# A change to a kernel

A Trainium2 kernel in raw Bass. Each change is traced through the code before it is run; then its result is given, and at the end why.

## The inputs

The reference program's inputs, by name, type and shape:

~~~text
x: float32 [3125, 128]
src: int32 [103125]
dst: int32 [103125]
edge_attr_32: float32 [103125, 32]
edge_attr_64: float32 [103125, 64]
edge_weight: float32 [103125]
L0_gnn_weight: float32 [128, 128]
L0_gnn_bias: float32 [128]
L1_gnn_rad_w0: float32 [64, 256]
L1_gnn_rad_b0: float32 [256]
L1_gnn_rad_w1: float32 [256, 128]
L1_gnn_rad_b1: float32 [128]
L1_gnn_sph_w0: float32 [32, 256]
L1_gnn_sph_b0: float32 [256]
L1_gnn_sph_w1: float32 [256, 128]
L1_gnn_sph_b1: float32 [128]
L1_gnn_wq: float32 [128, 128]
L1_gnn_wk: float32 [128, 128]
L1_gnn_wv: float32 [128, 128]
~~~

## The kernel

This version passes the check below. Parts that the changes do not touch are left out, as marked.

~~~python
from contextlib import ExitStack
import concourse.bass as bass
from concourse import mybir
P = 128
WIN = 42
PARTS = 3
DIGITS = 64
TILES = 4
GE = P * TILES
HEADS, HD = 8, 16
RAD, SPH, HID = 64, 32, 256
EPS = 1e-5
# ... lines 13 to 16 left out
CHUNK = 4
# ... lines 18 to 21 left out
SPANS = 3
SPAN_BATCHES = 12
# ... lines 24 to 26 left out
RING1 = 4
# ... lines 28 to 35 left out
class Step:
    def __init__(self, c, unroll=1, i=0, p=0, total=0):
        self.c, self.unroll, self.i, self.p, self.total = c, unroll, i, p, total
    @property
    def n(self):
        return self.i * self.unroll + self.c
    @property
    def tick(self):
        return self.p * self.total + self.n
    def before(self, k):
        return isinstance(self.n, int) and self.n < k
    def is_last(self, k=1):
        return isinstance(self.n, int) and self.n >= self.total - k
    def sub(self, r, j, total):
        return Step(self.c * r + j, self.unroll * r, self.i, self.p, total)
    def slot(self, k):
        return self.c % k
    def round(self, k):
        per_pass = (self.total - self.slot(k) + k - 1) // k
        return self.p * per_pass + self.turn(k)
    def turn(self, k):
        return self.i * (self.unroll // k) + self.c // k
    def __mul__(self, r):
        return self.sub(r, 0, self.total * r)
    def __add__(self, d):
        return Step(self.c + d, self.unroll, self.i, self.p, self.total)
    def __sub__(self, d):
        return self + (-d)
# ... lines 64 to 73 left out
def run_steps(eng, total, step, p=0, unroll=UNROLL, last=LAST):
# ... lines 75 to 77 left out
        step(Step(c, p=p, total=total))
# ... lines 79 to 82 left out
        step(Step(c, p=p, total=total))
# ... lines 84 to 87 left out
def build(nc, x, x_pad, src_idx, src_e, dst_e, dst_row, dst_first, cut_e, rad_t, sph_t, w_l0, b_l0, rad_w0, rad_b0,
          rad_w1, rad_b1, sph_w0, sph_b0, sph_w1, sph_b1, wq, wk, wv, out):
    N, D = x.shape
    NB = x_pad.shape[1]
    NP = NB * P
    G = dst_row.shape[0]
    COLS = G * TILES
    WINDOWS1, WINDOWS2 = -(-NP // NARROW), -(-NP // WIN)
    QROWS = PARTS * WIN
    PAIRS = G // 2
    UNITS = (PAIRS + 1) // 2
    COLS1 = UNITS * GATHERED + 1
    DENSE = COLS - COLS1
    COUNTED = DENSE // 2
# ... lines 102 to 104 left out
    PRODUCTS = -(-COUNTED // (SPANS * SPAN_BATCHES))
    assert 2 * SPANS * SPAN_BATCHES == 9 * CLOSE and PRODUCTS == (UNITS - 2) // CLOSE + 1
    OPEN = -(-(COUNTED - (PRODUCTS - 1) * SPANS * SPAN_BATCHES) // SPAN_BATCHES)
    CLEARS = (PRODUCTS - 1) * SPANS + OPEN
    MLPS2 = G - UNITS
    DEG_COLS = 18
    DEG_STEPS = -(-COLS // DEG_COLS)
# ... lines 112 to 114 left out
    XS_ACT = NB * 6 // 10, NB * 8 // 10, NB
    HI = NP // DIGITS
    with ExitStack() as ctx:
        def sb(name, shape, dt=F32):
            return ctx.enter_context(nc.sbuf_tensor(name, shape, dt))
# ... lines 120 to 122 left out
        def sem(name):
            return ctx.enter_context(nc.semaphore(name))
# ... lines 125 to 137 left out
        xs_hi = shared("xs_hi", [P, NB, D], F32R)
        late = sb("late", [P, 3 * 2 * GE + GE + 64])
# ... lines 140 to 145 left out
        w_sb = sb("w_sb", [P, 2, TILES * D])
        red = sb("red", [P, 2, TILES, HEADS])
        alpha = sb("alpha", [P, TILES, HEADS])
        rel0 = sb("rel0", [P, COLS])
# ... lines 150 to 152 left out
        relrow0 = sb("relrow0", [PAIRS, 2, GE])
        relrow = sb("relrow", [PAIRS, 2, GE], BF16)
        base_f = sb("base_f", [P, PAIRS])
        base_i = sb("base_i", [1, PAIRS], I32)
        base1_f = sb("base1_f", [P, UNITS])
        base1_i = sb("base1_i", [1, UNITS], I32)
        off = sb("off", [P, 1])
# ... lines 160 to 163 left out
        coff_i = sb("coff_i", [1, DENSE // 2], I32)
        span_f = sb("span_f", [1, PRODUCTS * SPANS])
        span_i = sb("span_i", [1, PRODUCTS * SPANS], I32)
        near = sb("near", [P, DENSE])
        hi8 = sb("hi8", [P, DENSE])
        key = sb("key", [P, DENSE])
        low_f = sb("low_f", [P, DENSE])
        iota_key = sb("iota_key", [P, KEYS], BF16)
        low_hot = sb("low_hot", [P, 2 * HOTS, LO], BF16)
        key_hot = sb("key_hot", [P, 2 * HOTS, KEYS], BF16)
        iota_win = sb("iota_win", [P, WIN])
        iota_part = sb("iota_part", [P, 1])
        iota_row = sb("iota_row", [1, WIN, PARTS])
# ... lines 177 to 182 stand in the diff
        w_l0_sb = sb("w_l0_sb", [P, D])
        b_l0_sb = sb("b_l0_sb", [P, D])
        wqkv = sb("wqkv", [P, 3 * D])
        w0_raw = sb("w0_raw", [P, 2, HID])
        w0_hi = sb("w0_hi", [P, 2, HID], F32R)
        w0_lo = sb("w0_lo", [P, 2, HID], F32R)
        b0 = sb("b0", [P, 4])
        w1 = sb("w1", [P, 4, D])
        b1_rows = sb("b1_rows", [2, D])
        table = sb("table", [P, 1])
        b1_full = sb("b1_full", [P, D])
        stats = sb("stats", [P, NB, 6])
        shift = sb("shift", [P, NB])
        meanvar = sb("meanvar", [P, NB, 2])
        rstd = sb("rstd", [P, NB])
        dst_f = sb("dst_f", [P, COLS])
# ... lines 199 to 202 left out
        def part_i(tile, at, n):
            return tile[:, at:at + n].bitcast(I32), at + n
        prod, to = part(late, 0, 2 * TILES * D)
        prod = prod.rearrange("p (k f) -> p k f", k=2)
        msg, to = part(late, to, 2 * TILES * D)
        msg = msg.rearrange("p (k t f) -> p k t f", k=2, t=TILES)
        relrow_sb, to = part_bf(late, to, 4 * GE)
        relrow_sb = relrow_sb.rearrange("p (k e) -> p k e", k=4)
        onehot_t, to = part_bf(late, to, 2 * GE)
        onehot_t = onehot_t.rearrange("p (k e) -> p k e", k=2)
        dst_ei, to = part_i(late, 0, COLS)
        half_i, to = part_i(late, to, 2 * DENSE)
        half_i = half_i.rearrange("p (k e) -> p k e", k=2)
        tile_i, to = part_i(late, to, COLS)
        dst_rowi, to = part_i(late, to, 2 * GE)
        dst_rowi = dst_rowi[0:PAIRS, :].rearrange("p (k e) -> p k e", k=2)
        base_bi, to = part_i(late, to, PAIRS)
        gath1 = [part(arena, at, 2 * TILES * D)[0]
                 for at in (0, 2 * TILES * D, 2 * (RING2 - 1) * TILES * D, 2 * (RING2 - 2) * TILES * D)]
        xs_sb, to = part(arena, 4 * TILES * D, NB * D)
        xs_sb = xs_sb.rearrange("p (b f) -> p b f", b=NB)
        check, to = part(arena, to, COLS + 2 * DENSE)
        src_i, to = part_i(arena, to, COLS)
        dig_i, _ = part_i(arena, 0, 2 * COLS)
        dig_i = dig_i.rearrange("p (k e) -> p k e", k=2)
        hi_hot, to = part_bf(arena, 0, 4 * HI * DEG_COLS)
        hi_hot = hi_hot.rearrange("p (k t a) -> p k t a", k=4, t=DEG_COLS)
        lo_hot, to = part_bf(arena, 4 * TILES * D, 4 * DIGITS * DEG_COLS)
        lo_hot = lo_hot.rearrange("p (k t a) -> p k t a", k=4, t=DEG_COLS)
        digits = hid[:, :, :, :].rearrange("p a b c -> p (a b c)")
        dig, to = part_bf(digits, 0, 4 * DEG_STEPS * DEG_COLS)
# ... lines 234 to 237 left out
        q_parts, to = part_bf(spare, 0, 4 * 3 * CHUNK * D)
        xs_lo = rounded[:, 4 * TILES * D:4 * TILES * D + NB * D].rearrange("p (b f) -> p b f", b=NB)
# ... lines 240 to 243 left out
        bank = [ctx.enter_context(nc.psum_tensor(f"bank{i}", [P, 512], F32)) for i in range(8)]
        hid1_ps, hid2_ps = bank[0:4], bank[0:3]
        w1_ps, w2_ps = bank[4:5], bank[3:5]
        count_ps = bank[5:7]
        sum1_ps = bank[7][:, 0:WIN]
        span_ps = bank[7][:, 3 * WIN:3 * WIN + SPANS * WIDE]
        q_ps = bank[5:7]
        sum2_ps = bank[7][:, 0:WIN]
        s_dst = sem("s_dst")
        s_dig = sem("s_dig")
        s_src = sem("s_src")
        s_wts = sem("s_wts")
        s_const = sem("s_const")
        s_part = sem("s_part")
        s_whi = sem("s_whi")
# ... lines 259 to 264 stand in the diff
        s_viol = sem("s_viol")
        s_hot = sem("s_hot")
        s_degmm = sem("s_degmm")
        s_degp = sem("s_degp")
        s_xsa = sem("s_xsa")
        s_xs = sem("s_xs")
        s_bias = sem("s_bias")
        s_biasc = sem("s_biasc")
        s_pass1 = sem("s_pass1")
# ... lines 274 to 279 left out
        s_zero = sem("s_zero")
        s_tile = sem("s_tile")
        s_idx1 = sems("s_idx1_", 4)
        s_gath1 = sems("s_gath1_", 2 * RING1)
        s_hot1 = sem("s_hot1")
        s_sum1 = sem("s_sum1")
        s_acc1 = sem("s_acc1")
# ... lines 287 to 310 left out
        s_rows = sem("s_rows")
# ... lines 312 to 316 left out
        mlp1, mlp2 = MlpSemaphores(sem, sems, 1, 2), MlpSemaphores(sem, sems, 2, 3)
# ... lines 318 to 360 left out
        def product(s):
            if s.is_last():
                return Step(PRODUCTS - 1, p=s.p, total=PRODUCTS)
            if s.c and s.c % CLOSE == 0:
                return Step(s.c // CLOSE - 1, s.unroll // CLOSE, s.i, s.p, PRODUCTS)
            return None
# ... lines 367 to 373 left out
        def _(sp):
# ... lines 375 to 441 left out
            with sp.Fori(0, n_pass1) as p:
# ... lines 443 to 451 left out
                for j in range(2):
                    head = Step(j, p=p + 1, total=UNITS)
# ... lines 454 to 490 left out
            for c in range(CHUNKS):
                n, rows = len(blocks(c)), slice(blocks(c)[0] * P, (blocks(c)[-1] + 1) * P)
# ... lines 493 to 495 left out
            for c in range(CHUNKS):
                n, rows = len(blocks(c)), slice(blocks(c)[0] * P, (blocks(c)[-1] + 1) * P)
# ... lines 498 to 548 left out
            with sp.Fori(0, n_pass2) as p:
                steps2(sp, sweep2, p)
                next_loads(p)
                sp.wait_ge(s_acc2, p * PAIRS + PAIRS)
# ... lines 553 to 565 left out
        def _(pool):
# ... lines 567 to 588 left out
            pool.wait_ge(s_cast, CAST.dst)
# ... lines 590 to 604 left out
            pool.wait_ge(s_cast, CAST.tile)
# ... lines 606 to 615 left out
            v = step(pool.tensor_tensor(coff[:, rest:DENSE], tile_f[:, rest:DENSE],
                                        tile_f[:, rest:rest + 1].to_broadcast([P, DENSE - rest]), ALU.subtract))
            step_wait(v)
            v = step(pool.tensor_scalar(check[:, COLS + COLS1:2 * COLS], coff[:, :], (WIDE - NARROW) / 2, None, ALU.subtract))
            assert v == SET.coff, v
            step(pool.tensor_copy(span_f[0:1, 0:whole], spans(tile_f)[0:1, :, 0]))
            v = step(pool.tensor_copy(span_f[0:1, whole:PRODUCTS * SPANS],
                                      tile_f[0:1, rest:rest + 1].to_broadcast([1, PRODUCTS * SPANS - whole])))
            assert v == SET.spans, v
            pool.wait_ge(s_whi, 1)
            v = step(pool.tensor_tensor(w0_lo[:, :, :], w0_raw[:, :, :], w0_hi[:, :, :].bitcast(F32), ALU.subtract))
            step_wait(v)
            for j in (1, 3):
                own = slice(j * SPH, (j + 1) * SPH)
# ... lines 630 to 635 stand in the diff
            def gather(pair, j, s_idx, s_gath, gath, table, width):
                k = pair.sub(2, j, 2 * pair.total).slot(len(s_gath))
                pool.sem_inc(s_go, 1)
                for t in range(TILES):
                    pool.indirect_dma_start(gath[:, k, t * width:(t + 1) * width], None, table,
                                            bass.IndirectOffsetOnAxis(ap=idx[:, pair.slot(4), j * TILES + t:j * TILES + t + 1], axis=0)
                                            ).then_inc(s_gath[k], 16)
            def sweep1(s):
# ... lines 644 to 649 stand in the diff
                                            bass.IndirectOffsetOnAxis(ap=idx[:, s.slot(4), t:t + 1], axis=0)
                                            ).then_inc(s_gath1[2 * s.slot(RING1) + t // TILES], 16)
            def sweep2(s):
                for pair in pairs2(s):
                    pool.wait_ge(s_idx2[pair.slot(4)], pair.round(4) * 16 + 16)
                    for j in range(2):
                        group = pair.sub(2, j, G)
                        if not group.before(RING2):
                            pool.wait_ge(s_msg, (group - RING2).tick + 1)
                        gather(pair, j, s_idx2, s_gath2, gath2, kv_d, 2 * D)
            def start_over(s_gath, done, s_again):
                pool.sem_inc(s_go, 1)
# ... lines 662 to 668 stand in the diff
                                     for b in range(RING1) for j in range(2)], s_again[0])
            for c in range(CHUNKS):
                own = nodes[:, blocks(c)[0]:blocks(c)[-1] + 1, :]
                pool.tensor_tensor(own, own, b_l0_sb[:, :].unsqueeze(1).to_broadcast([P, len(blocks(c)), D]),
                                   ALU.add).then_inc(s_biased, 1)
# ... lines 674 to 676 left out
            with pool.Fori(0, n_pass2) as p:
                steps2(pool, sweep2, p)
                pool.wait_ge(s_acc2, p * PAIRS + PAIRS)
                start_over(s_gath2, [16 * TILES * ((G + RING2 - 1 - j) // RING2) for j in range(RING2)], s_again[1])
        @block.scalar
        def _(act):
            act.wait_ge(s_pre, PRE.digits)
            act.activation(dig[:, 1, 0:COLS, :], dig_i[:, 1, :].unsqueeze(2).to_broadcast([P, COLS, 2]),
                           ACT.Copy).then_inc(s_dig, 1)
            act.wait_ge(s_dst, 48)
            act.activation(base_f[:, :], base_bi[:, :], ACT.Copy).then_inc(s_cast, 1)
            act.activation(base1_f[:, :], tile_i[:, 0:UNITS * GATHERED].rearrange("p (k t) -> p k t", t=GATHERED)[:, :, 0],
                           ACT.Copy).then_inc(s_cast, 1)
            act.activation(dst_f[:, :], dst_ei[:, :], ACT.Copy).then_inc(s_cast, 1)
            act.activation(tile_f[:, :].rearrange("p (k t) -> p k t", t=2),
                           tile_i[:, COLS1:COLS].rearrange("p (k t) -> p k t", t=2)[:, :, 0:1].to_broadcast([P, COUNTED, 2]),
                           ACT.Copy).then_inc(s_cast, 1)
            act.wait_ge(s_tile, 16)
            act.activation(relrow0[:, :, :], dst_rowi[:, :, :], ACT.Copy).then_inc(s_cast, 1)
            act.wait_ge(s_wts, WEIGHTS)
            act.activation(w0_hi[:, :, :], w0_raw[:, :, :], ACT.Copy).then_inc(s_whi, 1)
            act.activation(wqkv[:, 0:D], wqkv[:, 0:D], ACT.Copy, scale=1.0 / (HD ** 0.5 * AVG_NEIGHBORS)).then_inc(s_whi, 1)
            act.wait_ge(s_const, 6)
            act.activation(count[:, :], ones[:, 0:1].to_broadcast([P, SPANS * NB * WIDE]), ACT.Copy, scale=0.0).then_inc(s_fill, 1)
            act.activation(acc[:, :], ones[:, 0:1].to_broadcast([P, NP + WIDE]), ACT.Copy, scale=0.0).then_inc(s_fill, 1)
            act.wait_ge(s_pre, PRE.deg)
            act.activation(dinv[:, :], dinv[:, :], ACT.Sqrt).then_inc(s_degp, 1)
            act.wait_ge(s_pre, PRE.dinv)
            for b in range(XS_ACT[0], NB):
                act.activation(xs_sb[:, b, :], nodes[:, b, :], ACT.Copy, scale=dinv[:, b:b + 1]).then_inc(s_xsa, 1)
            xs_rows = xs_d.rearrange("(b p) f -> p b f", p=P)
            for j in range(2):
                act.wait_ge(s_pre, PRE.xs + j)
                act.dma_start(xs_rows[:, XS_DVE[j]:XS_DVE[j + 1], :],
                              xs_sb[:, XS_DVE[j]:XS_DVE[j + 1], :]).then_inc(s_xs, 16)
# ... lines 712 to 725 stand in the diff
            act.activation(b1_full[:, :], bank[4][:, 0:D], ACT.Copy).then_inc(s_biasc, 1)
            act.wait_ge(s_biasc, 1)
            def seed_bias(w_ps, mlp):
                act.activation(w_ps.rearrange("p (t f) -> p t f", t=TILES),
                               b1_full[:, :].unsqueeze(1).to_broadcast([P, TILES, D]), ACT.Copy).then_inc(mlp.s_seed, 1)
            def split_hi(s, mlp):
                k = s.slot(mlp.ring)
                act.wait_ge(mlp.s_x[k], (s.round(mlp.ring) + 1) * 48)
                if not s.before(2):
                    act.wait_ge(mlp.s_l1, ((s - 2).tick + 1) * 4)
                act.activation(xsplit[0:RAD, s.slot(2), :, :], xraw[:, k, :, :], ACT.Copy).then_inc(mlp.s_hi, 1)
            def silu(s, mlp):
                hid_ps = hid1_ps if mlp is mlp1 else hid2_ps
                for c in range(4):
                    act.wait_ge(mlp.s_l1, s.tick * 4 + c + 1)
                    if c == 0 and not s.before(2):
                        act.wait_ge(mlp.s_w, (s - 2).tick + 1)
                    act.activation(hid[:, s.slot(2), c, :], hid_ps[s.sub(4, c, 4 * s.total).slot(len(hid_ps))][:, :], ACT.Silu,
                                   bias=b0[:, c:c + 1]).then_inc(mlp.s_silu, 1)
            def activate(s, mlp):
# ... lines 746 to 751 stand in the diff
                if not s.is_last():
                    silu(s + 1, mlp)
            def sweep1(s):
                activate(s, mlp1)
                clear_counts(s)
                act.wait_ge(mlp1.s_w, s.tick + 1)
                if not s.before(2):
                    act.wait_ge(s_wstore[s.slot(2)], ((s - 2).round(2) + 1) * 16)
                act.activation(w_sb[:, s.slot(2), :], w1_ps[0][:, :], ACT.Copy).then_inc(s_wcopy, 1)
                if not s.is_last():
# ... lines 762 to 770 stand in the diff
                steps1(sweep1, p)
                for j in range(2):
                    act.wait_ge(s_wstore[j], (p + 1) * 16 * ((UNITS + 1 - j) // 2))
                act.wait_ge(s_acc1, p * UNITS + UNITS)
            def root(c, s_var, s_std):
# ... lines 776 to 783 left out
            def copy_transposes(c):
# ... lines 785 to 787 left out
                act.activation(acc[:, own], bank[2 + c % 2][:, cols], ACT.Copy).then_inc(s_trc, 1)
            def q_hi(c):
# ... lines 790 to 793 left out
                act.activation(q_parts[:, c % 4, 0, cols], bank[4 + c % 2][:, cols], ACT.Copy).then_inc(s_hi, 1)
            def q_mid(c):
                cols = slice(0, len(blocks(c)) * D)
                act.wait_ge(s_rest, c + 1)
                act.activation(q_parts[:, c % 4, 1, cols], q_rest[:, c % 2, cols], ACT.Copy).then_inc(s_mid, 1)
            def copy_kv(c):
                if c >= 4:
                    act.wait_ge(s_kvt[c % 4], c // 4 * 16)
                for b in blocks(c)[::2]:
                    n = min(2, NB - b)
                    act.wait_ge(s_proj, b + n)
                    act.activation(kv_out[:, c % 4, b % CHUNK:b % CHUNK + n, :].rearrange("p b f -> p (b f)"),
                                   bank[6 + b // 2 % 2][:, 0:n * 2 * D], ACT.Copy).then_inc(s_projc, 1)
# ... lines 807 to 836 left out
            with act.Fori(0, n_pass2) as p:
                steps2(act, sweep2, p)
                act.wait_ge(s_acc2, p * PAIRS + PAIRS)
# ... lines 840 to 846 left out
        def _(pe):
# ... lines 848 to 862 left out
            pe.wait_ge(s_pre, PRE.viol)
            pe.matmul(bank[0][:, 0:1], ones[:, :], small[:, 2:3], start=True, stop=True).then_inc(s_viol, 1)
            pe.wait_ge(s_pre, PRE.passes)
            n_pass1, n_pass2 = passes(pe, 1), passes(pe, 2)
# ... lines 867 to 873 stand in the diff
                if 0 in chunks:
                    pe.wait_ge(mlp.s_lo, s.tick + 1)
                for c in chunks:
                    if not s.before(1) or c >= k:
                        pe.wait_ge(mlp.s_silu, s.tick * 4 + c + 1 - k)
                    to = hid_ps[s.sub(4, c, 4 * s.total).slot(k)][:, :]
                    m, cols = c // 2, slice((c % 2) * P, (c % 2) * P + P)
                    mm = pe.matmul(to, w0_hi[:, m, cols], xsplit[:, b, m, :], start=True, stop=(m == 1))
                    if m == 0:
                        mm = pe.matmul(to, w0_lo[:, m, cols], xsplit[:, b, m, :], start=False, stop=True)
                    mm.then_inc(mlp.s_l1, 1)
            def layer2(s, mlp, w_ps, chunks=range(4)):
                b = s.slot(2)
                seeded = 1 if mlp is mlp1 else 2
                if 0 in chunks:
                    if s.before(seeded):
                        pe.matmul(w_ps[:, :], ones[0:2, :], b1_wide, start=True, stop=False, skip_group_check=True)
                    else:
                        earlier = Step(s.c - seeded, s.unroll, s.i, s.p, s.total - seeded)
                        pe.wait_ge(mlp.s_seed, earlier.tick + 1)
                for c in chunks:
                    pe.wait_ge(mlp.s_silu, s.tick * 4 + c + 1)
                    for t in range(TILES):
                        mm = pe.matmul(w_ps[:, t * D:(t + 1) * D], hid[:, b, c, t * P:(t + 1) * P], w1[:, c, :],
                                       start=False, stop=(c == 3), skip_group_check=True)
                if 3 in chunks:
                    mm.then_inc(mlp.s_w, 1)
            def add_tile(rows, b, k, n):
                return pe.matmul(bank[7][:, 0:3 * WIN], rows, onehot[:, b, k:k + 3, :].rearrange("p t n -> p (t n)"),
                                 start=(k == 0), stop=(k == n - 1), skip_group_check=True)
            def sum1(s):
                b, rows = s.slot(2), gath1[s.slot(RING1)]
# ... lines 906 to 912 stand in the diff
                    for t in range(j * TILES, min(j * TILES + TILES, tiles1(s))):
                        mm = add_tile(rows[:, t * D:(t + 1) * D], b, t, tiles1(s))
                mm.then_inc(s_sum1, 1)
            def count_batch(batch):
                pe.wait_ge(s_batch, batch.tick + 1)
                if not batch.before(2):
                    pe.wait_ge(s_add, (batch - 2).tick + 1)
                at_tile = 2 * batch.slot(HOTS)
                for t in range(2):
# ... lines 922 to 929 stand in the diff
                                       stop=(h == NB - 1 and xs is xs_lo), skip_group_check=True)
                mm.then_inc(s_span, 1)
            def sweep1(s):
# ... lines 933 to 949 stand in the diff
                    count_batch(batch)
                layer2(s, mlp1, w1_ps[0], range(2, 4))
                for batch in own[3:]:
                    count_batch(batch)
            with pe.Fori(0, n_pass1) as p:
                steps1(sweep1, p)
                pe.wait_ge(s_acc1, p * UNITS + UNITS)
                pe.wait_ge(s_again[0], p + 1)
                pe.wait_ge(s_wide, (p * PRODUCTS + PRODUCTS) * SPANS)
                pe.wait_ge(s_wcopy, p * UNITS + UNITS)
# ... lines 960 to 975 left out
            def project_kv(c):
                pe.wait_ge(s_trc, c + 1)
                for b in blocks(c):
                    if b >= 4 and b % 2 == 0:
                        pe.wait_ge(s_projc, b // 2 - 1)
                    to = b % 2 * 2 * D
# ... lines 982 to 1002 left out
            pe.wait_ge(s_projc, (NB + 1) // 2)
            pe.wait_ge(s_rest, CHUNKS)
            def expand_q(g):
# ... lines 1006 to 1011 left out
                for t in range(TILES):
                    to, edges = q_ps[j][:, t * D:(t + 1) * D], slice(t * P, (t + 1) * P)
# ... lines 1014 to 1073 left out
        def _(dve):
            done = [0]
            def pre(ins):
                done[0] += 1
                ins.then_inc(s_pre, 1)
                return done[0]
            def pre_wait(v):
                dve.wait_ge(s_pre, v)
            def pair_bcast(row):
                return row.unsqueeze(2).to_broadcast([P, PAIRS, 2 * TILES])
            def by_pair(t):
                return t.rearrange("p (g t) -> p g t", t=2 * TILES)
# ... lines 1086 to 1090 left out
            pre_wait(v)
            v = pre(dve.tensor_copy(dig[:, 0, 0:COLS, :], dig_i[:, 0, :].unsqueeze(2).to_broadcast([P, COLS, 2])))
            pre_wait(v)
            dve.wait_ge(s_dig, 1)
            def hots(s):
# ... lines 1096 to 1098 left out
                for j, (hot, w) in enumerate(((lo_hot, DIGITS), (hi_hot, HI))):
# ... lines 1100 to 1102 left out
                    last = dve.tensor_tensor(hot[:, b, :, :].rearrange("p t (a k) -> p t a k", k=2), digits, values,
                                             ALU.is_equal)
                last.then_inc(s_hot, 1)
# ... lines 1106 to 1111 left out
            pre_wait(v)
            v = pre(dve.tensor_tensor(deg[:, :], deg[:, :], deg_odd[:, :], ALU.add))
            pre_wait(v)
# ... lines 1115 to 1118 left out
            pre_wait(v)
# ... lines 1120 to 1123 left out
            pre_wait(v)
# ... lines 1125 to 1136 left out
            pre_wait(v)
            v = pre(dve.tensor_scalar(small[:, 0:1], small[:, 0:1], WIN / 2 - 0.25, None, ALU.is_gt))
            pre_wait(v)
            v = pre(dve.scalar_tensor_tensor(out=small[:, 1:2], in0=small[:, 1:2], scalar=NARROW / 2 - 0.25,
                                             in1=small[:, 0:1], op0=ALU.is_gt, op1=ALU.add))
            pre_wait(v)
# ... lines 1143 to 1150 left out
            pre_wait(v)
# ... lines 1152 to 1157 left out
            dve.wait_ge(s_cast, CAST.rows)
            v1 = pre(dve.tensor_scalar(base1_f[:, :], base1_f[:, :], small[:, 3:4], None, ALU.mult))
            pre(dve.tensor_scalar(span_f[:, :], span_f[:, :], small[0:1, 3:4], None, ALU.mult))
            pre(dve.tensor_scalar(coff_i[:, :], coff[0:1, :].rearrange("p (k t) -> p k t", t=2)[:, :, 0], small[0:1, 3:4], None, ALU.mult))
            pre(dve.tensor_scalar(small[:, 5:6], small[:, 3:4], float(WIN - NARROW), float(NARROW), ALU.mult, ALU.add))
            v_t = pre(dve.tensor_scalar(tile_f[:, :], tile_f[:, :], small[:, 3:4], None, ALU.mult))
            pre_wait(v1)
            most = UNITS * GATHERED
            pre(dve.tensor_tensor(rel1[:, 0:most].rearrange("p (g t) -> p g t", t=GATHERED),
                                  dst_f[:, 0:most].rearrange("p (g t) -> p g t", t=GATHERED),
                                  base1_f[:, :].unsqueeze(2).to_broadcast([P, UNITS, GATHERED]), ALU.subtract))
# ... lines 1169 to 1181 stand in the diff
                own = slice(0, COLS1)
                dve.tensor_scalar(base1_i[:, :], base1_f[0:1, :], off[0:1, 0:1], None, ALU.add).then_inc(s_pass1, 1)
                dve.tensor_scalar(span_i[:, :], span_f[:, :], off[0:1, 0:1], None, ALU.add).then_inc(s_pass1, 1)
                dve.tensor_scalar(rel[:, own], rel1[:, :], off[:, 0:1], None, ALU.subtract).then_inc(s_pass1, 1)
                dve.tensor_scalar(key[:, :], near[:, :], off[:, 0:1], float(KEY0), ALU.subtract, ALU.subtract).then_inc(s_pass1, 1)
                dve.wait_ge(s_pass1, p * PASS1 + 4)
                dve.tensor_scalar(check[:, own], rel[:, own], small[:, 5:6], 1024.0, ALU.is_ge, ALU.mult).then_inc(s_pass1, 1)
                dve.tensor_scalar(check[:, COLS:COLS + DENSE], key[:, :], float(NARROW - KEY0), 1024.0, ALU.is_ge, ALU.mult).then_inc(s_pass1, 1)
                dve.tensor_scalar(check[:, COLS + DENSE:COLS + 2 * DENSE], key[:, :], float(-KEY0), -1024.0, ALU.is_lt,
                                  ALU.mult).then_inc(s_pass1, 1)
                dve.tensor_scalar(off[:, :], off[:, :], float(NARROW), None, ALU.add).then_inc(s_pass1, 1)
                dve.tensor_tensor(key[:, :], key[:, :], hi8[:, :], ALU.add).then_inc(s_pass1, 1)
                dve.wait_ge(s_pass1, p * PASS1 + 9)
                dve.tensor_tensor(rel[:, own], rel[:, own], check[:, own], ALU.add).then_inc(s_pass1, 1)
                dve.tensor_tensor(key[:, :], key[:, :], check[:, COLS:COLS + DENSE], ALU.add).then_inc(s_pass1, 1)
                dve.wait_ge(s_pass1, p * PASS1 + 11)
                dve.tensor_tensor(key[:, :], key[:, :], check[:, COLS + DENSE:COLS + 2 * DENSE], ALU.add).then_inc(s_pass1, 1)
                dve.wait_ge(s_pass1, p * PASS1 + PASS1)
            def next_rows():
                dve.tensor_scalar(relrow[:, :, :], relrow0[:, :, :], off[0:PAIRS, 0:1], float(PARTS),
                                  ALU.subtract, ALU.mult).then_inc(s_rows, 1)
            def start_pass2(p):
                dve.tensor_scalar(base_i[:, :], base_f[0:1, :], off[0:1, 0:1], None, ALU.add).then_inc(s_pass2, 1)
                dve.tensor_scalar(rel[:, :], rel0[:, :], off[:, 0:1], None, ALU.subtract).then_inc(s_pass2, 1)
                dve.wait_ge(s_pass2, p * PASS2 + 2)
                dve.tensor_scalar(off[:, :], off[:, :], float(WIN), None, ALU.add).then_inc(s_pass2, 1)
# ... lines 1208 to 1212 left out
            def split_lo(s, mlp):
                dve.wait_ge(mlp.s_hi, s.tick + 1)
                k, b = s.slot(mlp.ring), s.slot(2)
                for m in range(2):
                    for half in (slice(0, GE // 2), slice(GE // 2, GE)):
                        last = dve.tensor_tensor(xsplit[RAD:P, b, m, half], xraw[:, k, m, half],
                                                 xsplit[0:RAD, b, m, half].bitcast(F32), ALU.subtract)
                last.then_inc(mlp.s_lo, 1)
            def load(row, first, n, most):
                _, values = nc.values_load_multi_w_load_instructions(
                    row[0:1, ds(first, n)], engines=[mybir.EngineType.DVE], min_val=0, max_val=most,
                    skip_runtime_bounds_check_because="the rows hold node numbers and offsets checked against the width")
                return values
            def add_window(base, width, ps, s_sum, value, s_acc, tick):
                dve.wait_ge(s_sum, value)
                here = acc[:, ds(base, width)]
                dve.tensor_tensor(here, here, ps, ALU.add).then_inc(s_acc, 1)
            def hots(batch):
                at_tile = 2 * batch.slot(HOTS)
                for t in range(2):
                    col = batch.n * 2 + t
                    dve.tensor_scalar(low_hot[:, at_tile + t, :], iota_key[:, KEY0:KEY0 + LO], low_f[:, ds(col, 1)], None, ALU.is_equal)
                    last = dve.tensor_scalar(key_hot[:, at_tile + t, :], iota_key[:, :], key[:, ds(col, 1)], None, ALU.is_equal)
                last.then_inc(s_batch, 1)
            def more_hots(batch):
                if not batch.is_last(HOTS):
                    dve.wait_ge(s_count, batch.tick + 1)
                    hots(batch + HOTS)
            def add_counts(batch, offset):
                span = span_of(batch)
                dve.wait_ge(s_count, batch.tick + 1)
                if not batch.before(1):
                    dve.wait_ge(s_add, batch.tick)
                if batch.c % SPAN_BATCHES == 0 and not span.before(SPANS):
                    dve.wait_ge(s_zero, span.p * CLEARS + span.c - SPANS + 1)
# ... lines 1248 to 1259 stand in the diff
                offsets = []
                def next_offset():
                    if len(offsets) < len(own):
                        offsets.extend(load(coff_i, own[len(offsets)].n, 1, WIDE - NARROW))
                def batch(j):
# ... lines 1265 to 1269 left out
                if product(s):
                    span_bases = load(span_i, (product(s) * SPANS).n, SPANS, NP - 1)
                    if own:
# ... lines 1273 to 1275 left out
                        dve.wait_ge(s_sum1, s.tick)
                        one_hot(s + 1, GATHERED, tiles1(s + 1)).then_inc(s_hot1, 1)
                    dve.wait_ge(s_acc1, s.tick)
# ... lines 1279 to 1283 left out
                else:
                    batch(0)
                    batch(1)
                    if not s.is_last(2):
                        split_lo(s + 2, mlp1)
                batch(2)
                if not product(s):
                    if not s.before(1):
                        dve.wait_ge(s_sum1, s.tick)
                    one_hot(s + 1, GATHERED, tiles1(s + 1)).then_inc(s_hot1, 1)
                if not s.before(1):
                    dve.wait_ge(s_acc1, s.tick)
                if product(s):
                    dve.wait_ge(s_wide, (product(s).tick + 1) * SPANS)
# ... lines 1298 to 1303 stand in the diff
                        dve.wait_ge(s_wide, k.tick * SPANS + j)
                    add_window(bases[j], WIDE, span_ps[:, j * WIDE:(j + 1) * WIDE], s_span, k.tick + 1, s_wide, k.tick)
# ... lines 1306 to 1324 stand in the diff
                    if b in own:
                        rows[b] = row(b)
                    if b - 1 in own:
                        dve.wait_ge(s_row, rows_done(b - 1))
                        dve.bn_stats(stats[:, b - 1, :], rows[b - 1]).then_inc(s_bn, 1)
# ... lines 1330 to 1332 left out
            def variance(c, s_mv, s_var):
                own = slice(blocks(c)[0], blocks(c)[-1] + 1)
                dve.wait_ge(s_mv, own.stop)
                dve.tensor_scalar(rstd[:, own], meanvar[:, own, 1], EPS, None, ALU.add).then_inc(s_var, 1)
# ... lines 1337 to 1340 left out
            def layer0_row(b):
# ... lines 1342 to 1345 left out
                dve.scalar_tensor_tensor(out=nodes[:, b, :], in0=bank[b // CHUNK % 2][:, at:at + D],
                                         scalar=dinv[:, b:b + 1], in1=nodes[:, b, :],
                                         op0=ALU.mult, op1=ALU.add).then_inc(s_row, 1)
                return nodes[:, b, :]
            def scale_and_shift(c, s_std, s_inv, s_shift):
# ... lines 1351 to 1353 left out
                dve.scalar_tensor_tensor(out=shift[:, own], in0=meanvar[:, own, 0], scalar=-1.0, in1=rstd[:, own],
                                         op0=ALU.mult, op1=ALU.mult).then_inc(s_shift, 1)
            def rest_of_q(c):
# ... lines 1357 to 1360 left out
                dve.tensor_tensor(q_rest[:, c % 2, cols], bank[4 + c % 2][:, cols], q_parts[:, c % 4, 0, cols],
                                  ALU.subtract).then_inc(s_rest, 1)
            def low_of_q(c):
                cols = slice(0, len(blocks(c)) * D)
                dve.wait_ge(s_mid, c + 1)
                dve.tensor_tensor(q_parts[:, c % 4, 2, cols], q_rest[:, c % 2, cols], q_parts[:, c % 4, 1, cols],
                                  ALU.subtract).then_inc(s_lo, 1)
# ... lines 1368 to 1394 left out
            def times_k(g):
# ... lines 1396 to 1400 left out
                dve.tensor_tensor(prod[:, j, :].rearrange("p (t f) -> p t f", t=TILES), kv(g)[:, :, 0, :],
                                  q_ps[j][:, :].rearrange("p (t f) -> p t f", t=TILES), ALU.mult).then_inc(s_qk, 1)
            def times_w(g, s=None, m=None):
# ... lines 1404 to 1411 left out
                dve.tensor_tensor(prod[:, j, :], prod[:, j, :], w, ALU.mult).then_inc(s_qkw, 1)
# ... lines 1413 to 1439 left out
            def last_step2(s):
                g, m, pairs = s.sub(4, 0, G), mlps2(s), pairs2(s)
                bases = load(base_i, s.n * 2 - 1, 2, NP - 1)
# ... lines 1443 to 1459 left out
            def sweep2(s):
# ... lines 1461 to 1464 left out
                if s.before(1):
# ... lines 1466 to 1472 left out
                    bases = load(base_i, 0, 1, NP - 1)
                else:
                    bases = load(base_i, s.n * 2 - 1, 2, NP - 1)
# ... lines 1476 to 1514 left out
            with dve.Fori(0, n_pass2) as p:
                start_pass2(p)
                steps2(dve, sweep2, p)
                dve.wait_ge(s_acc2, p * PAIRS + PAIRS)
# ... lines 1519 to 1522 left out
                statistics(c, layer1_row, s_ftr, lambda b: b // CHUNK + 1, s_fbn, s_fmv)
                variance(c, s_fmv, s_fvar)
                if c >= 1:
                    scale_and_shift(c - 1, s_fstd, s_finv, s_fshift)
# ... lines 1527 to 1532 stand in the diff
    dinv = 11
    xs = 12
    viol = 19
    half = 21
# ... lines 1537 to 1543 left out
class CAST:
    dst = 3
    tile = 4
    rows = 5
    all = 7
# ... lines 1549 to 1590 left out
~~~

## The check

Each version is built for the chip and then run in the instruction-level simulator with its race detector on. The run must end, and the outputs must be finite and agree with the reference within bounds. A version can fail by a data race, a semaphore race, a deadlock, NaN or inf, wrong values, a read of memory that it has not written, or a refusal by the build. The simulator fills memory that was never written with NaN and refuses most reads of bytes that still belong to an earlier tile.

## Change 1, to the kernel above

~~~diff
--- before.py
+++ after.py
@@ -177,6 +177,7 @@
         ident = sb("ident", [P, P])
         ones = sb("ones", [P, P])
         small = sb("small", [P, 16])
+        minus = sb("minus", [P, 1])
         dinv = sb("dinv", [P, NB])
         deg = sb("deg", [P, NB])
         deg_odd = sb("deg_odd", [P, NB])
@@ -259,6 +260,9 @@
         s_cast = sem("s_cast")
         s_table = sem("s_table")
         s_split = sem("s_split")
+        s_round = sem("s_round")
+        s_minus = sem("s_minus")
+        s_early = sem("s_early")
         s_biased = sem("s_biased")
         s_pre = sem("s_pre")
         s_set = sem("s_set")
@@ -630,6 +634,9 @@
                 v = step(pool.tensor_tensor(w0_hi[own, 1, :], w0_raw[own, 1, :], w0_hi[own, 1, :].bitcast(F32), ALU.subtract))
             assert v == SET.w0, v
             step_wait(v)
+            pool.wait_ge(s_pre, PRE.xs + 1)
+            own = slice(0, XS_ACT[0])
+            pool.tensor_copy(xs_hi[:, own, :], xs_sb[:, own, :]).then_inc(s_round, 1)
             pool.wait_ge(s_pre, PRE.passes)
             n_pass1 = passes(pool, 1)
             pool.wait_ge(s_xs, 64)
@@ -644,6 +651,8 @@
                 pool.wait_ge(s_idx1[s.slot(4)], s.round(4) * 16 + 16)
                 if not s.before(RING1):
                     pool.wait_ge(s_sum1, (s - RING1).tick + 1)
+                if s.c == RING1 - 1:
+                    pool.wait_ge(s_pass1, s.p * PASS1 + PASS1)
                 pool.sem_inc(s_go, 1)
                 for t in range(tiles1(s)):
                     pool.indirect_dma_start(gath1[s.slot(RING1)][:, t * D:(t + 1) * D], None, xs_d,
@@ -662,7 +671,6 @@
                 pool.inc_swdge_sem(s_gath, done, mode="sub")
                 pool.sem_inc(s_again, 1)
             with pool.Fori(0, n_pass1) as p:
-                pool.wait_ge(s_pass1, p * PASS1 + PASS1)
                 steps1(sweep1, p)
                 pool.wait_ge(s_acc1, p * UNITS + UNITS)
                 start_over(s_gath1, [16 * (TILES - j) * len(range(b, UNITS, RING1)) + (16 if j and b == (UNITS - 1) % RING1 else 0)
@@ -712,14 +720,12 @@
                 act.wait_ge(s_xsa, XS_ACT[j + 1] - XS_ACT[0])
                 act.dma_start(xs_rows[:, XS_ACT[j]:XS_ACT[j + 1], :],
                               xs_sb[:, XS_ACT[j]:XS_ACT[j + 1], :]).then_inc(s_xs, 16)
+            act.wait_ge(s_xsa, NB - XS_ACT[0])
+            own = slice(XS_ACT[0], NB)
+            act.activation(xs_hi[:, own, :], xs_sb[:, own, :], ACT.Copy).then_inc(s_round, 1)
             act.wait_ge(s_pre, PRE.half)
             act.activation(low_f[:, :], half_i[:, 0, :], ACT.Copy).then_inc(s_cast, 1)
             act.activation(hi8[:, :], half_i[:, 1, :], ACT.Copy, scale=float(NARROW)).then_inc(s_cast, 1)
-            act.wait_ge(s_pre, PRE.xs + 1)
-            act.wait_ge(s_xsa, NB - XS_ACT[0])
-            act.wait_ge(s_cast, CAST.all)
-            act.activation(xs_hi[:, :, :], xs_sb, ACT.Copy).then_inc(s_table, 1)
-            act.activation(table[:, :], b0[:, 0:1], ACT.Silu).then_inc(s_table, 1)
             act.wait_ge(s_pre, PRE.passes)
             n_pass1 = passes(act, 1)
             act.wait_ge(s_bias, 1)
@@ -746,6 +752,8 @@
                 if s.before(1):
                     split_hi(s, mlp)
                     split_hi(s + 1, mlp)
+                    if mlp is mlp1:
+                        act.activation(table[:, :], b0[:, 0:1], ACT.Silu).then_inc(s_table, 1)
                     silu(s, mlp)
                 if not s.is_last(2):
                     split_hi(s + 2, mlp)
@@ -762,9 +770,11 @@
                     act.wait_ge(s_wcopy, s.tick + 1)
                     seed_bias(w1_ps[0][:, :], mlp1)
             def clear_counts(s):
-                for j in reversed(range(SPANS)):
-                    k = product(s - j) if s.c >= j else None
-                    if k and (j < OPEN or not k.is_last()):
+                for c in range(s.c - SPANS, s.c + 1):
+                    k = product(Step(c, p=s.p, total=UNITS)) if c > 0 else None
+                    for j in range(OPEN if k and k.is_last() else SPANS if k else 0):
+                        if min(c + j, max(c, UNITS - 2)) != s.c:
+                            continue
                         act.wait_ge(s_span, k.tick + 1)
                         act.activation(counts[:, j, :, :], counts[:, j, :, :].bitcast(F32), ACT.Copy, scale=0.0).then_inc(s_zero, 1)
             with act.Fori(0, n_pass1) as p:
@@ -867,7 +877,6 @@
             pe.wait_ge(s_whi, 2)
             pe.wait_ge(s_set, SET.w0)
             pe.wait_ge(s_biasc, 1)
-            pe.wait_ge(s_split, 1)
             def layer1(s, mlp, chunks=range(4)):
                 b, hid_ps = s.slot(2), hid1_ps if mlp is mlp1 else hid2_ps
                 k = len(hid_ps)
@@ -906,7 +915,7 @@
                 pe.wait_ge(s_hot1, s.tick + 1)
                 if not s.before(1):
                     pe.wait_ge(s_acc1, s.tick)
-                if product(s):
+                if product(s) and not s.is_last():
                     pe.wait_ge(s_wide, (product(s).tick + 1) * SPANS)
                 for j in range(2):
                     pe.wait_ge(s_gath1[2 * s.slot(RING1) + j], gathered1(s, j))
@@ -922,8 +931,9 @@
                     mm = pe.matmul(count_ps[batch.slot(2)][:, 0:KEYS], low_hot[:, at_tile + t, :],
                                    key_hot[:, at_tile + t, :], start=(t == 0), stop=(t == 1))
                 mm.then_inc(s_count, 1)
-            def sum_spans(added):
+            def sum_spans(added, p):
                 pe.wait_ge(s_add, added)
+                pe.wait_ge(s_split, p + 1)
                 for h in range(NB):
                     for xs in (xs_hi, xs_lo):
                         mm = pe.matmul(span_ps, xs[:, h, :], counts[:, :, h, :], start=(h == 0 and xs is xs_hi),
@@ -933,17 +943,28 @@
                 own = batches(s)
                 if s.before(1):
                     layer1(s, mlp1)
+                    layer1(s + 1, mlp1)
+                    layer2(s, mlp1, w1_ps[0])
+                    count_batch(own[0])
+                    count_batch(own[1])
+                    sum1(s)
+                    for batch in own[2:]:
+                        count_batch(batch)
+                    return
                 if s.is_last():
+                    layer2(s, mlp1, w1_ps[0], range(2))
+                    sum1(s)
+                    layer2(s, mlp1, w1_ps[0], range(2, 4))
+                    pe.wait_ge(s_acc1, s.tick + 1)
+                    pe.wait_ge(s_zero, s.p * CLEARS + CLEARS - OPEN)
+                    sum_spans((s.p + 1) * COUNTED, s.p)
+                    return
+                layer1(s + 1, mlp1)
+                count_batch(own[0])
+                if product(s):
                     pe.wait_ge(s_acc1, s.tick)
-                    pe.wait_ge(s_zero, s.p * CLEARS + CLEARS - OPEN)
-                    sum_spans((s.p + 1) * COUNTED)
-                else:
-                    layer1(s + 1, mlp1)
-                    count_batch(own[0])
-                    if product(s):
-                        pe.wait_ge(s_acc1, s.tick)
-                        sum_spans(own[0].tick)
-                    count_batch(own[1])
+                    sum_spans(own[0].tick, s.p)
+                count_batch(own[1])
                 layer2(s, mlp1, w1_ps[0], range(2))
                 sum1(s)
                 for batch in own[2:3]:
@@ -1169,13 +1190,8 @@
             pre(dve.tensor_tensor(rel1[:, most:COLS1], dst_f[:, most:COLS1], base1_f[:, UNITS - 1:UNITS], ALU.subtract))
             pre_wait(v_t)
             pre(dve.tensor_tensor(near[:, :], dst_f[:, COLS1:COLS], tile_f[:, :], ALU.subtract))
+            dve.memset(minus[:, :], -1.0).then_inc(s_minus, 1)
             v = pre(dve.memset(off[:, :], 0.0))
-            dve.wait_ge(s_xs, 64)
-            dve.wait_ge(s_table, 1)
-            for b in range(0, NB, 2):
-                own = slice(b, min(NB, b + 2))
-                last = dve.tensor_tensor(xs_lo[:, own, :], xs_sb[:, own, :], xs_hi[:, own, :].bitcast(F32), ALU.subtract)
-            last.then_inc(s_split, 1)
             pre_wait(v)
             n_pass1 = passes(dve, 1)
             def start_pass1(p):
@@ -1248,12 +1264,41 @@
                 here = counts[:, span.slot(SPANS), :, ds(offset, NARROW)]
                 dve.tensor_tensor(here, here.bitcast(F32), count_ps[batch.slot(2)][:, 0:KEYS].rearrange("p (h w) -> p h w", h=NB),
                                   ALU.add).then_inc(s_add, 1)
+            def low_xs(s):
+                if s.c == 1:
+                    dve.wait_ge(s_xs, 64)
+                    dve.wait_ge(s_round, 2)
+                    dve.wait_ge(s_minus, s.p + 1)
+                for b in range(2 * (s.c - 1), NB, 6):
+                    own = slice(b, min(NB, b + 2))
+                    last = dve.scalar_tensor_tensor(out=xs_lo[:, own, :], in0=xs_hi[:, own, :].bitcast(F32), scalar=minus[:, 0:1],
+                                                    in1=xs_sb[:, own, :], op0=ALU.mult, op1=ALU.add)
+                if s.c == 3:
+                    last.then_inc(s_split, 1)
+                    dve.wait_ge(s_split, s.p + 1)
+                    dve.memset(minus[:, :], 0.0).then_inc(s_minus, 1)
+            def rows_of_sweep2(p):
+                dve.tensor_scalar(base_f[:, :], base_f[:, :], small[:, 3:4], None, ALU.mult).then_inc(s_early, 1)
+                dve.tensor_scalar(small[0:PAIRS, 4:5], relrow0[:, 0, 0:1], small[0:PAIRS, 3:4], None, ALU.mult).then_inc(s_early, 1)
+                dve.wait_ge(s_early, p * EARLY + 2)
+                dve.tensor_tensor(by_pair(rel0[:, :]), by_pair(dst_f[:, :]), pair_bcast(base_f[:, :]), ALU.subtract).then_inc(s_early, 1)
+                dve.tensor_scalar(relrow0[:, :, :], relrow0[:, :, :], small[0:PAIRS, 4:5], None, ALU.subtract).then_inc(s_early, 1)
+                dve.wait_ge(s_early, p * EARLY + 4)
+                dve.tensor_scalar(relrow[:, :, :], relrow0[:, :, :], float(PARTS), None, ALU.mult).then_inc(s_early, 1)
+                dve.wait_ge(s_early, p * EARLY + 5)
             def sweep1(s):
                 own = batches(s)
+                if s.is_last():
+                    bases = load(base1_i, s.n, 1, NP - 1)
+                    span_bases = load(span_i, (product(s) * SPANS).n, SPANS, NP - 1)
+                    dve.wait_ge(s_acc1, s.tick)
+                    add_window(bases[0], WIN, sum1_ps, s_sum1, s.tick + 1, s_acc1, s.tick)
+                    rows_of_sweep2(s.p)
+                    dve.wait_ge(s_acc1, s.tick + 1)
+                    add_spans(product(s), span_bases)
+                    return
                 if s.before(1):
                     one_hot(s, GATHERED, tiles1(s)).then_inc(s_hot1, 1)
-                    split_lo(s, mlp1)
-                    split_lo(s + 1, mlp1)
                     for j in range(HOTS):
                         hots(own[0] + j)
                 bases = load(base1_i, s.n, 1, NP - 1)
@@ -1298,6 +1343,8 @@
                 add_window(bases[0], WIN, sum1_ps, s_sum1, s.tick + 1, s_acc1, s.tick)
                 for j in range(3, len(own)):
                     batch(j)
+                if 1 <= s.c <= 3:
+                    low_xs(s)
             def add_spans(k, bases):
                 for j in range(SPANS):
                     if j:
@@ -1306,19 +1353,15 @@
             dve.wait_ge(s_fill, 3)
             dve.wait_ge(s_cast, CAST.all)
             with dve.Fori(0, n_pass1) as p:
+                head = Step(0, p=p, total=UNITS)
+                split_lo(head, mlp1)
+                split_lo(head + 1, mlp1)
                 start_pass1(p)
                 steps1(sweep1, p)
                 dve.wait_ge(s_wide, (p * PRODUCTS + PRODUCTS) * SPANS)
                 dve.wait_ge(s_zero, p * CLEARS + CLEARS)
-            v_off = pre(dve.memset(off[:, :], 0.0))
-            v = pre(dve.tensor_scalar(base_f[:, :], base_f[:, :], small[:, 3:4], None, ALU.mult))
-            v_rb = pre(dve.tensor_scalar(small[0:PAIRS, 4:5], relrow0[:, 0, 0:1], small[0:PAIRS, 3:4], None, ALU.mult))
-            pre_wait(v)
-            pre(dve.tensor_tensor(by_pair(rel0[:, :]), by_pair(dst_f[:, :]), pair_bcast(base_f[:, :]), ALU.subtract))
-            pre_wait(v_rb)
-            v = pre(dve.tensor_scalar(relrow0[:, :, :], relrow0[:, :, :], small[0:PAIRS, 4:5], None, ALU.subtract))
-            pre_wait(v)
-            next_rows()
+            dve.memset(off[:, :], 0.0).then_inc(s_rows, 1)
+            dve.wait_ge(s_rows, 1)
             def statistics(c, row, s_row, rows_done, s_bn, s_mv):
                 own, rows = blocks(c), {}
                 for b in range(own[0], own[-1] + 3):
@@ -1527,6 +1570,7 @@
             scale_and_shift(CHUNKS - 1, s_fstd, s_finv, s_fshift)
 PASS1 = 12
 PASS2 = 3
+EARLY = 5
 class PRE:
     digits = 1
     deg = 9
~~~

### Trace

1. Hunks in order.
- New SBUF column `minus`; new semaphores `s_round`, `s_minus`, `s_early`.
- Pool copies blocks 0..XS_ACT[0] of `xs_hi`; ACT copies the rest, where one ACT instruction used to write it all.
- Pool's `s_pass1` wait moves from the pass head to `s.c == RING1 - 1`.
- The Silu into `table` moves into the pass; `clear_counts` is rewritten.
- PE loses its `s_split` wait before the loop; `sum_spans` gains one per pass; PE's first and last steps are reordered, on banks 0-7.
- DVE makes `xs_lo` in steps 1 to 3 (`low_xs`); the preparation of sweep 2 moves into the last step (`rows_of_sweep2`); `split_lo` moves ahead of `start_pass1`.

2. `xs_hi` writers. Pool waits `PRE.xs + 1`, the same value under which ACT stores the second DVE part, so blocks below XS_ACT[0] are ready. ACT waits `s_xsa >= NB - XS_ACT[0]`, all of its own blocks. The slices are disjoint and together cover NB. Pool has SBUF operands only, and it already writes the F32R tile `w0_lo`. What else `shared` places under `xs_hi` is left out, as is the reason for the removed `CAST.all` wait, so that stays open.

3. `low_xs`. `xs_lo` takes `rounded[:, 4 * TILES * D:...]`, at the offsets of `xs_sb` in `arena`. If `rounded` is the same memory, the operation is in place. Does running it every pass destroy the value? In pass 0 `minus` is -1, so out = xs - hi. At c == 3 DVE waits `s_split >= p + 1` and sets `minus` to 0. In pass 1 out = 0*hi + lo, which is lo again. The scheme is idempotent. `s_minus` is 1 after setup and 2 after pass 0; pass 1 waits for 2.
Coverage: c=1 takes b=0,6,..; c=2 takes 2,8,..; c=3 takes 4,10,.., in pairs, so every block once. Before the first overwrite, `s_xs` 64 ends the four stores out of `xs_sb` and `s_round` 2 ends both copies. Both tensor inputs span all partitions, so they start in one quadrant, and `minus` is a legal [P,1] scalar.

4. PE reading `xs_hi` and `xs_lo`. `pe.wait_ge(s_split, p + 1)` stands in `sum_spans`, and `s_split` follows `s_round`. The first product is at c = 8 (2*3*12 = 72 = 9*CLOSE gives CLOSE 8), after step 3. For the rewrite in pass 1 against PE's reads in pass 0, DVE ends the pass with `s_wide >= (p * PRODUCTS + PRODUCTS) * SPANS`, each increment of which follows `s_span`. Ordered.

5. Pool's late `s_pass1` wait. `start_pass1` writes `check`, which lies in `arena` after `xs_sb`. `gath1` slots 0 and 1 occupy words 0 to 4*TILES*D, below `xs_sb`. Slot 2 is the highest stretch listed, at 2*(RING2-1)*TILES*D, and slot 3 lies just under it. Can `check` reach slot 2? RING2, NB and COLS are left out, so it cannot be summed. Slot 3 is the lower of the two, and it is the one first used at c = 3, where the wait now stands; that agrees with a `check` that ends inside slot 3. In later passes, PE's reads of slots 0 to 2 are over by `pool.wait_ge(s_acc1, p * UNITS + UNITS)`.

6. `clear_counts`, with UNITS = 19 as an example. Product c=8: j=0,1,2 at steps 8, 9, 10. Product c=16: UNITS-2 = 17, so min(16,17), min(17,17), min(18,17) give 16, 17, 17. The last, c=18: max(18,17) = 18, so all OPEN at 18. Total (PRODUCTS-1)*SPANS + OPEN = CLEARS. PE's last step waits for `CLEARS - OPEN`, all issued by step 17. No cycle there.

7. Last step. PE: half of `layer2`, `sum1`, the other half, wait `s_acc1` tick+1, `s_zero`, `sum_spans`. DVE: `add_window` after `s_sum1`, `rows_of_sweep2`, wait `s_acc1` tick+1, `add_spans` after `s_span`. ACT waits for `s_span` in `clear_counts` before `s_w`. Does PE need ACT in this step? The silu for the last step came from `silu(s + 1, mlp)` one step before, and the seed from the end of that step, so it does not. Bank 7: PE's `sum_spans` comes only after DVE's `add_window` has read `sum1_ps`. `sum1` no longer waits on its own product, which now comes later; an earlier product's reads were awaited in the `sum1` of that product's step.
Is a batch lost by the early returns? The old last step waited for all COUNTED before its `own[2:3]` and never counted `own[0]`, so `own` is empty there.

8. First step. PE does `layer1(0)`, `layer1(1)`, `layer2(0)`, two counts, `sum1`, the other counts. `layer1(1)` needs `s_lo` 2: DVE issues both `split_lo` before `start_pass1`, and ACT's `split_hi` for 0 and 1 depend on loads. `layer2(0)` needs `silu(0)`, which needs only `layer1(0)`. DVE's `batch(2)` waits for a count after `sum1(0)`; that needs `s_hot1`, issued at the head of DVE's step, and gathers, which do not wait for DVE until c = 3 and then only for `start_pass1`. No cycle. Bank 4 in the next pass is guarded by `pe.wait_ge(s_wcopy, p * UNITS + UNITS)`.

9. `xsplit` in the next pass: ACT waited `s_l1` of the last step inside its silu, so `split_hi` follows PE's reads, and `split_lo` follows `s_hi`. Closed.

10. `rows_of_sweep2` runs every pass. `base_f` times the column `small[:, 3:4]`: a second multiplication changes nothing for 0 or 1, which its use as a selector (`small[:, 5:6]` picks WIN or NARROW) supports. `relrow0` less its own first element: after pass 0 with flag 1 that element is 0, so the second subtraction is of 0. `rel0` is recomputed from `dst_f`, unchanged. Waits at 2, 4 and 5 separate each DVE write from its DVE read, as the Trainium skill's Vector engine page demands, since its DRAIN does not make a same-engine read-after-write safe; EARLY = 5 matches five increments.
The value of `relrow` equals the old one with `off` 0. The old `next_rows` gave `s_rows` 1; now the memset of `off` gives it, after `s_early` has proved `relrow` written, so a consumer at 1 is right. `dve.wait_ge(s_rows, 1)` orders `off` before `start_pass2`.

11. Removed waits. `s_table` lost its printed waiter and now counts passes; a hidden waiter cannot be seen. PE's old `s_split` wait is covered for weights by `SET.w0`, `s_whi`, `s_biasc`. No `pre(...)` before the loop was added or removed, so PRE values hold. SBUF grows by one column, semaphores by three; the totals are not printed.

12. Weighing. No printed line breaks. The riskiest new access is the early gather into slots 0 to 2 beside DVE's writes of `check`; the wait at `s.c == RING1 - 1` closes it if `check` ends below slot 2. Next comes the in-place `xs_lo`, closed by `s_round`, `s_xs` and `s_split`. The forecast is a pass, with the hidden arena sizes as the main doubt, which would show as a data race.

Verdict before the run: it passes the check (chance of passing: 80 in 100).

### Result

The version failed with a data race.

~~~text
RaceCondition: Single-core race (core 0)
WRITE(late) without proper synchronization with prior op WRITE(xs_hi) which is Pool instruction #30, but this WRITE is only synchronized with Pool instructions through #24.
Prior Instruction I-1944 :  PL TensorCopy wait:S[s_pre]>=13 out=[dt.float32r@xs_hi_set:[[3200, 128], [1, 1920]]] in=[dt.float32@arena_set+2048:[[8192, 128], [1, 1920]]]  update:S[s_round]++1
Current Instruction I-15596 : DVE TensorScalarPtr out=[dt.int32@late_set+808:[[3648, 128], [1, 450]]] in=[dt.int32@arena_set+7314:[[8192, 128], [1, 450]], 127] op0=AluOpType.bitwise_and reverse0=False op1=AluOpType.bypass reverse1=False apply_transpose=False is_tensor_scalar_addr=False is_scalar_tensor_tensor=False is_tensor_tensor_scan=False negate_second_output=False  update:S[s_pre]++1
~~~

## Trying a fix

The message sets DVE's write of 450 words at `late_set+808` against Pool's `tensor_copy` of 1920 words into `xs_hi`, waiting only `s_pre` 13. With COLS 808 and DENSE 450, word 808 starts `half_i`; its source, 7314, is `src_i` plus COLS1 358. So `late` and `xs_hi` likely share their bytes through `shared`. Pool covers words 0 to 1919 before DVE fills `half_i` and ACT casts it: digits and rounded values would mix. The change removed `act.wait_ge(s_cast, CAST.all)`, the seventh cast, which follows `PRE.half`. Both writers need that wait. ACT's half, words 1920 to 3199, lies over `tile_i` and `dst_rowi`, and also moved ahead of the last casts; it is mended too. Delaying the two copies keeps the split.

~~~diff
--- before.py
+++ after.py
@@ -636,4 +636,5 @@
             step_wait(v)
             pool.wait_ge(s_pre, PRE.xs + 1)
+            pool.wait_ge(s_cast, CAST.all)
             own = slice(0, XS_ACT[0])
             pool.tensor_copy(xs_hi[:, own, :], xs_sb[:, own, :]).then_inc(s_round, 1)
@@ -721,10 +722,11 @@
                 act.dma_start(xs_rows[:, XS_ACT[j]:XS_ACT[j + 1], :],
                               xs_sb[:, XS_ACT[j]:XS_ACT[j + 1], :]).then_inc(s_xs, 16)
-            act.wait_ge(s_xsa, NB - XS_ACT[0])
-            own = slice(XS_ACT[0], NB)
-            act.activation(xs_hi[:, own, :], xs_sb[:, own, :], ACT.Copy).then_inc(s_round, 1)
             act.wait_ge(s_pre, PRE.half)
             act.activation(low_f[:, :], half_i[:, 0, :], ACT.Copy).then_inc(s_cast, 1)
             act.activation(hi8[:, :], half_i[:, 1, :], ACT.Copy, scale=float(NARROW)).then_inc(s_cast, 1)
+            act.wait_ge(s_xsa, NB - XS_ACT[0])
+            act.wait_ge(s_cast, CAST.all)
+            own = slice(XS_ACT[0], NB)
+            act.activation(xs_hi[:, own, :], xs_sb[:, own, :], ACT.Copy).then_inc(s_round, 1)
             act.wait_ge(s_pre, PRE.passes)
             n_pass1 = passes(act, 1)
~~~

The seven printed casts make `CAST.all` reachable, and it follows `PRE.half`, so both copies come after the last write and cast of `half_i`. No printed step before it needs Pool past this point, so no cycle appears; no count or space changes. The early gathers also fit: `check` ends at word 6956, likely below slot 2. The remaining risk is a second race behind this one, in the left-out users of `late` or the reordered last step. Chance of passing: 77 in 100.

The patched version passed the check.

The run confirms that the patch ends the reported race, which Pool's wait orders, and that nothing behind it trips the check; the patched version was not run on a chip. The patch cures the fault and gives up the early start of both copies. "Both writers need that wait" is too strong: ACT's words miss `half_i`, and the casts of `tile_i` and `dst_rowi` end at `CAST.rows`. That hunk was not tested alone. The base of `xs_hi` and slot 2's place rest on left-out lines.

## Why change 1 failed

Two writes to shared bytes need an order between them; the message itself states this rule. Before the change, ACT waited for `PRE.half`, read both halves into `low_f` and `hi8` and waited for its own casts before it wrote `xs_hi`, so that write came after both the writes and the casts of `half_i`.

A chip could be harmed (not run): the Trainium skill's overview calls unsynchronised access to the same memory a real hazard. Here a DVE write after Pool's spoils `xs_hi`, and a Pool write after DVE's spoils `half_i` unless ACT has already read it.

The trace in hindsight. Step 2 went wrong. It noted that "the reason for the removed `CAST.all` wait" was unknown and left it open, yet step 12 said "No printed line breaks". The removed `act.wait_ge(s_cast, CAST.all)` stood directly before the write of `xs_hi`, while that write reads only `xs_sb`, which no cast produces. The last two casts read `half_i`, printed as a part of `late`, so the wait pointed to `late` bytes lying under `xs_hi`. `PRE.xs` 12 against `PRE.half` 21 then shows that both new copies could start before `half_i` was announced. Step 11 listed removed waits without this one.

Step 12 ranked the gathers beside `check` as the riskiest access and the arena as the main doubt. The race was in `late`, and the patched version passes with those gathers as the change left them. Step 6's UNITS = 19 was only an example: COLS 808 and DENSE 450 give UNITS 51, for which its clear count also holds.

To carry over. When a write is moved earlier, past a wait or with a wait in front of it dropped, ask which reads and writes that wait ordered it after and which bytes they touch. If the moved instruction needs none of those results, treat the wait as protecting its destination bytes until shown otherwise.
